# A change to a kernel

A Trainium2 kernel in raw Bass. Each change is traced through the code before it is run; then its result is given, and at the end why.

## The inputs

From the reference program:

~~~python
kernel_name = 'mk_prb_d1_jaxref_r8_5e7d71'
_drawn_inputs = setup_inputs
def setup_inputs(seed: int=0):
    np.random.seed(seed)
    _w = jnp.asarray
    def _L0_attn_setup():
        import jax, jax.numpy as jnp
        import numpy as np
        key = jax.random.key(seed)
        ks = jax.random.split(key, 5)
        B, S, D = (1, 512, 256)
        H, Dh = (16, 128)
        scale = 1.0 / np.sqrt(D).astype(np.float32)
        return {'x': jax.random.normal(ks[0], (B, S, D), dtype=jnp.float32), 'W_K': jax.random.normal(ks[1], (H, Dh, D), dtype=jnp.float32) * scale, 'W_Q': jax.random.normal(ks[2], (H, Dh, D), dtype=jnp.float32) * scale, 'W_V': jax.random.normal(ks[3], (H, Dh, D), dtype=jnp.float32) * scale, 'W_O': jax.random.normal(ks[4], (D, H * Dh), dtype=jnp.float32) * scale}
    _L0_attn_in = _L0_attn_setup()
    def _L0_ffn_setup():
        import jax, jax.numpy as jnp
        import numpy as np
        B, S, D, H = (4, 256, 256, 1024)
        def fwht(x):
            orig_shape = x.shape
            n = orig_shape[-1]
            x = x.reshape(-1, n)
            h = 1
            while h < n:
                xb = x.reshape(-1, n // (2 * h), 2, h)
                a = xb[:, :, 0, :]
                b = xb[:, :, 1, :]
                x = jnp.stack([a + b, a - b], axis=2).reshape(-1, n)
                h *= 2
            scale = jnp.asarray(1.0 / np.sqrt(n), dtype=x.dtype)
            return (x * scale).reshape(orig_shape)
        key = jax.random.key(seed)
        kx, k1, k2, k3 = jax.random.split(key, 4)
        x = jax.random.normal(kx, (B, S, D), dtype=jnp.float32)
        W1 = jax.random.normal(k1, (H, D), dtype=jnp.float32) * (1.0 / np.sqrt(D))
        W2 = jax.random.normal(k2, (D, H), dtype=jnp.float32) * (1.0 / np.sqrt(H))
        W3 = jax.random.normal(k3, (H, D), dtype=jnp.float32) * (1.0 / np.sqrt(D))
        return {'x': x, 'W1': W1, 'W2': W2, 'W3': W3}
    _L0_ffn_in = _L0_ffn_setup()
    _d = {'L0_attn_x': _L0_attn_in['x'], 'L0_attn_W_K': _L0_attn_in['W_K'], 'L0_attn_W_Q': _L0_attn_in['W_Q'], 'L0_attn_W_V': _L0_attn_in['W_V'], 'L0_attn_W_O': _L0_attn_in['W_O'], 'L0_ffn_W1': _L0_ffn_in['W1'], 'L0_ffn_W2': _L0_ffn_in['W2'], 'L0_ffn_W3': _L0_ffn_in['W3']}
    _x0 = _d['L0_attn_x']
    _d['L0_attn_x'] = jax.random.normal(jax.random.fold_in(jax.random.key(seed), 1), (1, 2048, 256), dtype=_x0.dtype)
    del _x0
    return _d
def setup_inputs(seed=0):
    import zlib
    import numpy as np
    out = dict(_drawn_inputs(seed))
    spreads = {}
    factors = {}
    for name, (base, spread) in spreads.items():
        noise = np.random.default_rng([zlib.crc32(name.encode()), seed]).standard_normal(out[name].shape)
        drawn = base * np.exp(spread * noise) if base else spread * noise
        out[name] = jnp.asarray(drawn.astype(out[name].dtype))
    for name, factor in factors.items():
        out[name] = (out[name] * factor).astype(out[name].dtype)
    return out
~~~

## The kernel

This version passes the check below. Parts that the changes do not touch are left out, as marked.

~~~python
from contextlib import ExitStack
import concourse.bass as bass
from concourse import mybir
F32 = mybir.dt.float32
F32R = mybir.dt.float32r
BF16 = mybir.dt.bfloat16
ALU = mybir.AluOpType
ACT = mybir.ActivationFunctionType
AX_X = mybir.AxisListType.X
P = 128
BANK = 512
CHUNK_Q = 256
EPS = 1e-5
def attention_ffn_kernel(nc, x, w_heads, w1t, w3t, w2t, hadamard, out):
    S, D = x.shape
    HEADS = w_heads.shape[0]
    HID = w1t.shape[2]
    KD = D // P
    TILES = S // P
    QUARTERS = S // BANK
    PER_Q = BANK // P
    HT = HID // P
    CHUNKS = S // CHUNK_Q
    SCALE = float(P) ** -0.5
    HAD_SCALE = float(HID) ** -0.5
    assert D == 256 and S == 2048 and HT == 8 and KD == 2
    def banks_of(j):
# ... lines 28 to 33 stand in the diff
        return 2 * (j % 2) if j < 8 else 0
    with ExitStack() as ctx:
        def sb(name, shape, dt):
            return ctx.enter_context(nc.sbuf_tensor(name, shape, dt))
        def sem(name):
            return ctx.enter_context(nc.semaphore(name))
        ps = ctx.enter_context(nc.psum_tensor("ps", [P, 8 * BANK], F32))
        def bank(b, lo=0, hi=BANK):
            return ps[:, b * BANK + lo:b * BANK + hi]
        TRANS, Z, WOUT = 4, 6, 7
        acc = sb("acc", [P, TILES, D], F32)
        xt_hi = sb("xt_hi", [P, KD, S], F32R)
        xt_lo = sb("xt_lo", [P, KD, S], F32R)
        ident = sb("ident", [P, P], F32)
        ident_bf = sb("ident_bf", [P, P], BF16)
        ones = sb("ones", [P, 1], F32)
        mask_bf = sb("mask_bf", [P, P], BF16)
        k_hi, k_lo = sb("k_hi", [P, S], F32R), sb("k_lo", [P, S], F32R)
        q_hi, q_lo = sb("q_hi", [P, S], F32R), sb("q_lo", [P, S], F32R)
        v_hi, v_lo = sb("v_hi", [P, S], F32R), sb("v_lo", [P, S], F32R)
        pt_hi = sb("pt_hi", [P, 2 * TILES * CHUNK_Q], F32R)
        pt_lo = sb("pt_lo", [P, 2 * TILES * CHUNK_Q], F32R)
        probs = sb("probs", [P, 2, S], F32)
        z_hi, z_lo = sb("z_hi", [P, CHUNK_Q], F32R), sb("z_lo", [P, CHUNK_Q], F32R)
        w_raw = sb("w_raw", [P, 4, D], F32)
        wqkv_hi, wqkv_lo = sb("wqkv_hi", [P, 3, D], F32R), sb("wqkv_lo", [P, 3, D], F32R)
# ... lines 60 to 65 stand in the diff
        mean_var = sb("mean_var", [P, TILES, 2], F32)
        inv_var = sb("inv_var", [P, TILES], F32)
# ... lines 68 to 73 stand in the diff
        w1_hi, w3_hi, w2_hi, hid_hi = (region(pt_hi, i, 2048) for i in range(4))
        w1_lo, w3_lo, w2_lo, hid_lo = (region(pt_lo, i, 2048) for i in range(4))
        w1_raw, w3_raw = probs[:, 0, :], probs[:, 1, :]
        gate = [probs[:, 0, i * BANK:(i + 1) * BANK] for i in range(2)]
        hidden = [probs[:, 1, i * BANK:(i + 1) * BANK] for i in range(2)]
        pt_hi4 = pt_hi[:, :].rearrange("p (b t q) -> p b t q", b=2, t=TILES)
        pt_lo4 = pt_lo[:, :].rearrange("p (b t q) -> p b t q", b=2, t=TILES)
        x_loaded = [sem(f"x_loaded{i}") for i in range(QUARTERS)]
        w1_loaded, w3_loaded = sem("w1_loaded"), sem("w3_loaded")
        w2_loaded, had_loaded = sem("w2_loaded"), sem("had_loaded")
        head_loaded = sem("head_loaded")
        out_stored = sem("out_stored")
        const_ready = sem("const_ready")
        stats_done, aggr_done, eps_done, inv_done = (
            sem("stats_done"), sem("aggr_done"), sem("eps_done"), sem("inv_done"))
        rstd_done, xn_done, xn_transposed = sem("rstd_done"), sem("xn_done"), sem("xn_transposed")
        xt_hi_done, xt_lo_done = sem("xt_hi_done"), sem("xt_lo_done")
        had_product, had_copied, w2_summed = sem("had_product"), sem("had_copied"), sem("w2_summed")
        w2_hi_done, w2_lo_done = sem("w2_hi_done"), sem("w2_lo_done")
        w13_hi_done, w13_lo_done = sem("w13_hi_done"), sem("w13_lo_done")
        gate_product, up_product = sem("gate_product"), sem("up_product")
        gate_done, hidden_done = sem("gate_done"), sem("hidden_done")
        hid_hi_done, hid_lo_done = sem("hid_hi_done"), sem("hid_lo_done")
        ffn_product, ffn_added = sem("ffn_product"), sem("ffn_added")
        wqkv_split, wo_split, pool_hi = sem("wqkv_split"), sem("wo_split"), sem("pool_hi")
        projected, proj_hi, proj_lo = sem("projected"), sem("proj_hi"), sem("proj_lo")
# ... lines 100 to 120 stand in the diff
            sp.wait_ge(xn_transposed, KD * QUARTERS)
            sp.dma_start(w_raw[:, :, :], w_heads[0]).then_inc(head_loaded, 16)
            with sp.Fori(1, HEADS) as h:
                sp.wait_ge(wo_split, h)
# ... lines 125 to 131 stand in the diff
        def _(pool):
            pool.memset(ident[:, :], 0.0).then_inc(const_ready, 1)
            pool.memset(ident_bf[:, :], 0.0).then_inc(const_ready, 1)
            pool.memset(mask_bf[:, :], 0.0).then_inc(const_ready, 1)
            pool.memset(ones[:, :], 1.0).then_inc(const_ready, 1)
            pool.wait_ge(const_ready, 4)
            for t in (ident, ident_bf):
                pool.affine_select(out=t[:, :], in_=t[:, :], compare_op=ALU.not_equal, fill=1.0, base=0,
                                   pattern=[[-1, P]], channel_multiplier=1).then_inc(const_ready, 1)
            pool.affine_select(out=mask_bf[:, :], in_=mask_bf[:, :], compare_op=ALU.is_ge,
                               fill=-1e10 * SCALE, base=0, pattern=[[-1, P]],
                               channel_multiplier=1).then_inc(const_ready, 1)
            pool.wait_ge(had_copied, 2)
            src, dst = w2_b, w2_a
            for r in range(3):
                w = D << r
                s = src[:, :].rearrange("p (g two w) -> p g two w", two=2, w=w)
                d = dst[:, :].rearrange("p (g two w) -> p g two w", two=2, w=w)
                if r:
                    pool.wait_ge(w2_summed, 2 * r)
                pool.tensor_tensor(d[:, :, 0, :], s[:, :, 0, :], s[:, :, 1, :], ALU.add).then_inc(w2_summed, 1)
                pool.tensor_tensor(d[:, :, 1, :], s[:, :, 0, :], s[:, :, 1, :], ALU.subtract
                                   ).then_inc(w2_summed, 1)
                src, dst = dst, src
            def split_qkv():
                pool.tensor_tensor(wqkv_hi[:, :, :], w_raw[:, 0:3, :], ones[:, :].to_broadcast([P, 3, D]), ALU.mult).then_inc(pool_hi, 1)
            def split_qkv_lo():
                pool.tensor_tensor(wqkv_lo[:, :, :], w_raw[:, 0:3, :], wqkv_hi[:, :, :].bitcast(F32),
                                   ALU.subtract).then_inc(wqkv_split, 1)
            def split_wo():
                pool.tensor_tensor(wo_hi[:, :], w_raw[:, 3, :], ones[:, :].to_broadcast([P, D]), ALU.mult).then_inc(pool_hi, 1)
            def split_wo_lo():
                pool.tensor_tensor(wo_lo[:, :], w_raw[:, 3, :], wo_hi[:, :].bitcast(F32),
                                   ALU.subtract).then_inc(wo_split, 1)
            pool.wait_ge(head_loaded, 16)
            split_qkv()
            pool.wait_ge(pool_hi, 1)
            split_qkv_lo()
# ... lines 170 to 185 stand in the diff
                act.wait_ge(had_product, 2 * i + 2)
                act.activation(w2_b[:, i * 1024:(i + 1) * 1024], ps[:, i * 1024:(i + 1) * 1024], ACT.Copy,
                               scale=HAD_SCALE).then_inc(had_copied, 1)
            for c in range(QUARTERS):
                act.wait_ge(inv_done, c + 1)
                act.activation(rstd[:, c * PER_Q:(c + 1) * PER_Q], inv_var[:, c * PER_Q:(c + 1) * PER_Q],
                               ACT.Sqrt).then_inc(rstd_done, 1)
            for c in range(QUARTERS):
                for k in range(KD):
                    act.wait_ge(xn_transposed, KD * c + k + 1)
                    act.copy(xt_hi[:, k, c * BANK:(c + 1) * BANK], bank(TRANS + 2 * (c % 2) + k)
                             ).then_inc(xt_hi_done, 1)
            act.wait_ge(w1_loaded, 16)
            act.copy(w1_hi, w1_raw).then_inc(w13_hi_done, 1)
            act.wait_ge(w3_loaded, 16)
            act.copy(w3_hi, w3_raw).then_inc(w13_hi_done, 1)
            act.wait_ge(w13_lo_done, 2)
            act.wait_ge(w2_summed, 6)
            act.copy(w2_hi, w2_a[:, :]).then_inc(w2_hi_done, 1)
            def hidden_to_hi(c, t):
                act.wait_ge(hidden_done, HT * c + t + 1 + G_FREE)
                act.copy(hid_hi[:, (t % 4) * BANK:(t % 4 + 1) * BANK], hidden[t % 2]).then_inc(hid_hi_done, 1)
            with act.Fori(0, QUARTERS) as c:
                for t in range(HT):
                    act.wait_ge(gate_product, HT * c + t + 1)
                    act.activation(gate[t % 2], bank(2 * (t % 2)), ACT.Silu).then_inc(gate_done, 1)
                    if t >= 1:
                        hidden_to_hi(c, t - 1)
                hidden_to_hi(c, HT - 1)
            def project(hh, first, last):
                for i in range(first, last):
# ... lines 217 to 223 stand in the diff
                    n = min(4, j + 1 - 4 * g)
                    at = TB[j] + g
                    act.wait_ge(transposed, HEAD_BANKS * h + at + 1)
# ... lines 227 to 258 stand in the diff
        @block.vector
        def _(dve):
            def normalize(c):
                dve.wait_ge(rstd_done, c + 1)
                if c:
                    dve.wait_ge(xn_transposed, KD * c)
                for t in range(PER_Q):
                    i = c * PER_Q + t
                    dve.tensor_scalar(xn[:, t, :], acc[:, i, :], mean_var[:, i, 0:1], rstd[:, i:i + 1],
                                      ALU.subtract, ALU.mult).then_inc(xn_done, 1)
            def xt_to_lo(c):
                for k in range(KD):
                    dve.wait_ge(xt_hi_done, KD * c + k + 1)
                    sl = slice(c * BANK, (c + 1) * BANK)
                    dve.tensor_tensor(xt_lo[:, k, sl], bank(TRANS + 2 * (c % 2) + k),
                                      xt_hi[:, k, sl].bitcast(F32), ALU.subtract).then_inc(xt_lo_done, 1)
            for c in range(QUARTERS):
                q = slice(c * PER_Q, (c + 1) * PER_Q)
                dve.wait_ge(x_loaded[c], 16)
                for t in range(PER_Q):
                    dve.bn_stats(stats[:, t, :], acc[:, c * PER_Q + t, :]).then_inc(stats_done, 1)
                dve.wait_ge(stats_done, PER_Q * (c + 1))
                for t in range(PER_Q):
                    dve.bn_aggr(mean_var[:, c * PER_Q + t, :], stats[:, t, :]).then_inc(aggr_done, 1)
                dve.wait_ge(aggr_done, PER_Q * (c + 1))
                dve.tensor_scalar(inv_var[:, q], mean_var[:, q, 1], EPS, None, ALU.add).then_inc(eps_done, 1)
                dve.wait_ge(eps_done, c + 1)
                dve.reciprocal(inv_var[:, q], inv_var[:, q]).then_inc(inv_done, 1)
            for c in range(QUARTERS):
# ... lines 288 to 292 left out
            xt_to_lo(QUARTERS - 1)
# ... lines 294 to 296 left out
            dve.memset(bank_max[:, 1, :], 0.0).then_inc(hidden_done, G_FREE)
            dve.memset(bank_max[:, 2, :], 0.0).then_inc(hid_lo_done, G_FREE)
            dve.memset(bank_max[:, 0, :], 0.0).then_inc(ffn_added, 1)
            dve.wait_ge(w2_hi_done, 1)
            dve.tensor_tensor(w2_lo, w2_a[:, :], w2_hi.bitcast(F32), ALU.subtract).then_inc(w2_lo_done, 1)
            def hidden_to_lo(c, t):
                sl = slice((t % 4) * BANK, (t % 4 + 1) * BANK)
                dve.wait_ge(hid_hi_done, HT * c + t + 1)
                dve.tensor_tensor(hid_lo[:, sl], hidden[t % 2], hid_hi[:, sl].bitcast(F32),
                                  ALU.subtract).then_inc(hid_lo_done, 1)
            with dve.Fori(0, QUARTERS) as c:
                for t in range(HT):
                    dve.wait_ge(up_product, HT * c + t + 1)
                    dve.wait_ge(gate_done, HT * c + t + 1)
                    dve.wait_ge(hid_lo_done, HT * c + t - 1 + G_FREE)
                    dve.tensor_tensor(hidden[t % 2], gate[t % 2], bank(2 * (t % 2) + 1), ALU.mult
                                      ).then_inc(hidden_done, 1)
                    if t >= 1:
                        hidden_to_lo(c, t - 1)
                hidden_to_lo(c, HT - 1)
                for t in range(PER_Q):
                    a = acc[:, bass.ds(c * PER_Q + t, 1), :].rearrange("p a d -> p (a d)")
                    dve.wait_ge(ffn_product, PER_Q * c + t + 1)
                    dve.tensor_tensor(a, bank(TRANS + t, 0, D), a, ALU.add).then_inc(ffn_added, 1)
# ... lines 321 to 327 stand in the diff
                    hi, lo = ((k_hi, k_lo), (q_hi, q_lo), (v_hi, v_lo))[which]
# ... lines 329 to 352 stand in the diff
                    at = TB[j] + g
                    dve.wait_ge(p_hi_done, HEAD_BANKS * h + at + 1)
                    where = (slice(None), (j // 2) % 2, slice(4 * g, 4 * g + n), slice((j % 2) * P, (j % 2 + 1) * P))
                    dve.tensor_tensor(pt_lo4[where], bank(TRANS + at % 2, 0, n * P).rearrange("p (t q) -> p t q", q=P),
                                      pt_hi4[where].bitcast(F32), ALU.subtract).then_inc(p_lo_done, 1)
                def z_to_lo(c):
                    dve.wait_ge(z_hi_done, CHUNKS * h + c + 1)
# ... lines 360 to 406 stand in the diff
        @block.tensor
        def _(pe):
            def mm3(dst, a, b, start, stop):
                pe.matmul(dst, a[0], b[0], start=start, stop=False, skip_group_check=True)
                pe.matmul(dst, a[0], b[1], start=False, stop=False, skip_group_check=True)
                return pe.matmul(dst, a[1], b[0], start=False, stop=stop, skip_group_check=True)
            pe.wait_ge(had_loaded, 16)
            pe.wait_ge(w2_loaded, 16)
            for i in range(4):
                pe.matmul(bank(i), had, w2_a[:, i * BANK:(i + 1) * BANK], start=True, stop=True
                          ).then_inc(had_product, 1)
            pe.wait_ge(const_ready, 7)
            for c in range(QUARTERS):
                pe.wait_ge(xn_done, PER_Q * (c + 1))
                if c >= 2:
                    pe.wait_ge(xt_lo_done, KD * (c - 1))
                for k in range(KD):
                    for t in range(PER_Q):
                        ins = pe.transpose(bank(TRANS + 2 * (c % 2) + k, t * P, (t + 1) * P),
                                           xn[:, t, k * P:(k + 1) * P], ident[:, :])
                    ins.then_inc(xn_transposed, 1)
            pe.wait_ge(xt_lo_done, KD * QUARTERS)
            pe.wait_ge(w13_lo_done, 2)
            pe.wait_ge(w2_lo_done, 1)
            def down(c, t):
                pe.wait_ge(hid_lo_done, HT * c + t + 1 + G_FREE)
                if t == 0:
                    pe.wait_ge(ffn_added, PER_Q * c + 1)
                for q in range(PER_Q):
                    sl = slice((t % 4) * BANK + q * P, (t % 4) * BANK + (q + 1) * P)
                    ins = mm3(bank(TRANS + q, 0, D), (hid_hi[:, sl], hid_lo[:, sl]),
                              (w2_hi[:, t * D:(t + 1) * D], w2_lo[:, t * D:(t + 1) * D]), t == 0, t == HT - 1)
                    if t == HT - 1:
                        ins.then_inc(ffn_product, 1)
            with pe.Fori(0, QUARTERS) as c:
                for t in range(HT):
                    pe.wait_ge(hidden_done, HT * c + t - 1 + G_FREE)
                    for b, hi, lo, done in ((0, w1_hi, w1_lo, gate_product), (1, w3_hi, w3_lo, up_product)):
                        for k in range(KD):
                            sl = slice(k * HID + t * P, k * HID + (t + 1) * P)
                            xs = (xt_hi[:, k, bass.ds(c * BANK, BANK)], xt_lo[:, k, bass.ds(c * BANK, BANK)])
                            ins = mm3(bank(2 * (t % 2) + b), (hi[:, sl], lo[:, sl]), xs, k == 0, k == KD - 1)
                        ins.then_inc(done, 1)
                    if t >= 2:
                        down(c, t - 2)
                down(c, HT - 2)
                down(c, HT - 1)
# ... lines 454 to 483 stand in the diff
                    diagonal = b == banks_of(j) - 1
                    ins = mm3(dst, (q_hi[:, qs], q_lo[:, qs]), (k_hi[:, ks], k_lo[:, ks]), True, not diagonal)
                    if diagonal:
                        ins = pe.matmul(bank(first_bank(j) + b, n - P, n), ident_bf[:, :], mask_bf[:, :],
                                        start=False, stop=True, skip_group_check=True)
# ... lines 489 to 502 stand in the diff
                        if i % 4 == 0 or i == first:
                            pe.wait_ge(p_lo_done, HEAD_BANKS * h + TB[2 * c + 1] + i // 4 + 1 + T_FREE)
                        lo = P if i == 2 * c + 1 else 0
                        ks = slice(i * P, (i + 1) * P)
                        ins = mm3(bank(Z, lo, CHUNK_Q), (v_hi[:, ks], v_lo[:, ks]),
                                  (pt_hi4[:, c % 2, i, lo:CHUNK_Q], pt_lo4[:, c % 2, i, lo:CHUNK_Q]),
                                  i == 0, i == 2 * c + 1)
                    if last == 2 * c + 2:
# ... lines 511 to 517 stand in the diff
                        qs = slice(t * P, (t + 1) * P)
# ... lines 519 to 535 stand in the diff
                    if s >= 5 and s % 2:
                        output((s - 5) // 2)
                    part = []
                    if s >= 3 and s % 2:
                        c = (s - 3) // 2
                        part = [(c, 0, (c + 1) // 2), (c, (c + 1) // 2, c + 1)]
# ... lines 542 to 564 stand in the diff
def kernel(L0_attn_x, L0_attn_W_K, L0_attn_W_Q, L0_attn_W_V, L0_attn_W_O, L0_ffn_W1, L0_ffn_W2, L0_ffn_W3):
    import numpy as np
    import concourse.bacc as bacc
    from concourse.bass_utils import run_bass_kernel_spmd
    x = np.ascontiguousarray(L0_attn_x)[0]
    heads, dh, d = L0_attn_W_Q.shape
    hid = L0_ffn_W1.shape[0]
    def by_model(w):
        return np.asarray(w).T.reshape(d // P, P, -1).transpose(1, 0, 2)
    def head_weights(w):
        return np.asarray(w).transpose(0, 2, 1).reshape(heads, d // P, P, dh).transpose(0, 2, 1, 3).reshape(
            heads, P, -1)
    w_o = np.asarray(L0_attn_W_O).T.reshape(heads, dh, d)
    h128 = np.array([[1 - 2 * (bin(i & j).count("1") & 1) for j in range(P)] for i in range(P)], np.float32)
    arrays = {
        "x": x,
        "w_heads": np.ascontiguousarray(np.stack(
            [head_weights(L0_attn_W_Q), head_weights(L0_attn_W_K), head_weights(L0_attn_W_V), w_o], axis=2)),
        "w1t": np.ascontiguousarray(by_model(L0_ffn_W1)),
        "w3t": np.ascontiguousarray(by_model(L0_ffn_W3)),
        "w2t": np.ascontiguousarray(np.asarray(L0_ffn_W2).T.reshape(hid // P, P, d).transpose(1, 0, 2)),
        "hadamard": h128,
    }
    nc = bacc.Bacc("TRN2", target_bir_lowering=False, num_devices=1)
# ... lines 589 to 594 left out
~~~

## The check

Each version is built for the chip and then run in the instruction-level simulator with its race detector on. The run must end, and the outputs must be finite and agree with the reference within bounds. A version can fail by a data race, a semaphore race, a deadlock, NaN or inf, wrong values, a read of memory that it has not written, or a refusal by the build. The simulator fills memory that was never written with NaN and refuses most reads of bytes that still belong to an earlier tile.

## Change 1, to the kernel above

~~~diff
--- before.py
+++ after.py
@@ -28,6 +28,13 @@
         return j // PER_Q + 1
     TB = [sum(banks_of(i) for i in range(j)) for j in range(TILES + 1)]
     HEAD_BANKS = TB[TILES]
+    def exps_of(j):
+        return 1 if banks_of(j) <= 2 else 2
+    def maxima_of(j):
+        n = banks_of(j)
+        return [(0, 2)] + [(b, b + 1) for b in range(2, n)] if n > 2 else [(b, b + 1) for b in range(n)]
+    EX = [sum(exps_of(i) for i in range(j)) for j in range(TILES + 1)]
+    MX = [sum(len(maxima_of(i)) for i in range(j)) for j in range(TILES + 1)]
     def first_bank(j):
         if j < 4:
             return j
@@ -60,6 +67,7 @@
         wo_hi, wo_lo = sb("wo_hi", [P, D], F32R), sb("wo_lo", [P, D], F32R)
         bank_max = sb("bank_max", [P, TILES, 4], F32)
         neg_max = sb("neg_max", [P, TILES], F32)
+        row_part = sb("row_part", [P, TILES, 2], F32)
         row_sum = sb("row_sum", [P, TILES], F32)
         row_rcp = sb("row_rcp", [P, TILES], F32)
         stats = sb("stats", [P, PER_Q, 6], F32)
@@ -68,6 +76,7 @@
         rstd = sb("rstd", [P, TILES], F32)
         w2_a, w2_b = sb("w2_a", [P, HT * D], F32), sb("w2_b", [P, HT * D], F32)
         had = w2_b[:, HT * D - P:HT * D]
+        share = w2_a[:, 0:4 * D].rearrange("p (b t d) -> p b t d", b=2, t=2)
         xn = w_raw
         def region(t, at, n):
             return t[:, at * 2048:at * 2048 + n]
@@ -100,21 +109,26 @@
         scored, maxed, negmaxed, exped = sem("scored"), sem("maxed"), sem("negmaxed"), sem("exped")
         transposed, p_hi_done, p_lo_done = sem("transposed"), sem("p_hi_done"), sem("p_lo_done")
         z_product, z_hi_done, z_lo_done = sem("z_product"), sem("z_hi_done"), sem("z_lo_done")
-        wo_product, rcp_done, out_added = sem("wo_product"), sem("rcp_done"), sem("out_added")
+        wo_product, rcp_done, summed = sem("wo_product"), sem("rcp_done"), sem("summed")
+        shared, out_added = sem("shared"), sem("out_added")
         PROJ = 3 * QUARTERS
         G_FREE = 2
         T_FREE = 2
         Z_FREE = 1
         W_FREE = 1
+        SHARE_FREE = 2
+        V_STEPS = [(2 * QUARTERS, 2 * QUARTERS + 2), (2 * QUARTERS + 2, 2 * QUARTERS + 3),
+                   (2 * QUARTERS + 3, PROJ)]
+        def proj_bank(i):
+            return i % QUARTERS if i < 2 * QUARTERS else (Z, WOUT)[i % 2]
         block = ctx.enter_context(nc.Block())
         @block.sync
         def _(sp):
             x_v = x.rearrange("(c t p) d -> c p t d", p=P, t=PER_Q)
             out_v = out.rearrange("(c t p) d -> c p t d", p=P, t=2)
-            sp.dma_start(acc[:, 0:PER_Q, :], x_v[0]).then_inc(x_loaded[0], 16)
             sp.dma_start(had, hadamard).then_inc(had_loaded, 16)
             sp.dma_start(w2_a[:, :], w2t.rearrange("p t d -> p (t d)")).then_inc(w2_loaded, 16)
-            for c in range(1, QUARTERS):
+            for c in range(QUARTERS):
                 sp.dma_start(acc[:, c * PER_Q:(c + 1) * PER_Q, :], x_v[c]).then_inc(x_loaded[c], 16)
             sp.dma_start(w1_raw, w1t.rearrange("p k h -> p (k h)")).then_inc(w1_loaded, 16)
             sp.dma_start(w3_raw, w3t.rearrange("p k h -> p (k h)")).then_inc(w3_loaded, 16)
@@ -125,7 +139,7 @@
                 sp.dma_start(w_raw[:, :, :], w_heads[bass.ds(h, 1)].rearrange("a p c d -> (a p) c d")
                              ).then_inc(head_loaded, 16)
             for c in range(CHUNKS):
-                sp.wait_ge(out_added, W_FREE + CHUNKS * (HEADS - 1) + c + 1)
+                sp.wait_ge(out_added, SHARE_FREE + CHUNKS * (HEADS - 1) + c + 1)
                 sp.dma_start(out_v[c], acc[:, 2 * c:2 * c + 2, :]).then_inc(out_stored, 16)
             sp.wait_ge(out_stored, 16 * CHUNKS)
         @block.gpsimd
@@ -170,16 +184,25 @@
             split_wo()
             pool.wait_ge(pool_hi, 2)
             split_wo_lo()
-            with pool.Fori(1, HEADS) as h:
-                pool.wait_ge(head_loaded, 16 * h + 16)
-                pool.wait_ge(projected, PROJ * h)
+            def add_outputs(h):
+                for c in range(CHUNKS):
+                    pool.wait_ge(shared, CHUNKS * h + c + 1 + W_FREE)
+                    pool.tensor_tensor(acc[:, 2 * c:2 * c + 2, :], share[:, c % 2, :, :],
+                                       acc[:, 2 * c:2 * c + 2, :], ALU.add).then_inc(out_added, 1)
+            pool.wait_ge(ffn_added, PER_Q * QUARTERS + 1)
+            pool.memset(share[:, 0, 0, 0:4], 0.0).then_inc(out_added, SHARE_FREE)
+            with pool.Fori(0, HEADS - 1) as h:
+                pool.wait_ge(head_loaded, 16 * h + 32)
+                pool.wait_ge(projected, PROJ * h + PROJ)
                 split_qkv()
-                pool.wait_ge(pool_hi, 2 * h + 1)
+                pool.wait_ge(pool_hi, 2 * h + 3)
                 split_qkv_lo()
-                pool.wait_ge(wo_product, CHUNKS * h)
+                add_outputs(h)
+                pool.wait_ge(wo_product, CHUNKS * h + CHUNKS)
                 split_wo()
-                pool.wait_ge(pool_hi, 2 * h + 2)
+                pool.wait_ge(pool_hi, 2 * h + 4)
                 split_wo_lo()
+            add_outputs(HEADS - 1)
         @block.scalar
         def _(act):
             for i in range(2):
@@ -217,7 +240,7 @@
                     which, b = i // QUARTERS, i % QUARTERS
                     dst = (k_hi, q_hi, v_hi)[which]
                     act.wait_ge(projected, PROJ * hh + i + 1)
-                    act.activation(dst[:, b * BANK:(b + 1) * BANK], bank(b), ACT.Copy,
+                    act.activation(dst[:, b * BANK:(b + 1) * BANK], bank(proj_bank(i)), ACT.Copy,
                                    scale=SCALE if which == 1 else 1.0).then_inc(proj_hi, 1)
             def head(h, last):
                 def p_to_hi(j, g):
@@ -227,32 +250,53 @@
                     act.copy(pt_hi4[:, (j // 2) % 2, 4 * g:4 * g + n, (j % 2) * P:(j % 2 + 1) * P],
                              bank(TRANS + at % 2, 0, n * P).rearrange("p (t q) -> p t q", q=P)
                              ).then_inc(p_hi_done, 1)
+                def exponentials(j):
+                    L, at = (j + 1) * P, first_bank(j) * BANK
+                    for e in range(exps_of(j)):
+                        lo, hi = e * 2 * BANK, min(L, (e + 1) * 2 * BANK)
+                        if e == 0:
+                            act.wait_ge(negmaxed, TILES * h + j + 1)
+                        act.activation(probs[:, j % 2, lo:hi], ps[:, at + lo:at + hi], ACT.Exp,
+                                       bias=neg_max[:, j:j + 1], accum_out=row_part[:, j, e:e + 1]
+                                       ).then_inc(exped, 1)
                 def z_to_hi(c):
                     act.wait_ge(z_product, CHUNKS * h + c + 1)
                     act.copy(z_hi[:, :], bank(Z, 0, CHUNK_Q)).then_inc(z_hi_done, 1)
-                for s in range(TILES + 1):
+                def output(c):
+                    act.wait_ge(rcp_done, CHUNKS * h + c + 1)
+                    act.wait_ge(out_added, CHUNKS * h + c - 1 + SHARE_FREE)
+                    act.wait_ge(wo_product, CHUNKS * h + c + 1)
+                    for t in range(2):
+                        j = 2 * c + t
+                        ins = act.activation(share[:, c % 2, t, :], bank(WOUT, t * D, (t + 1) * D), ACT.Copy,
+                                             scale=row_rcp[:, j:j + 1])
+                    ins.then_inc(shared, 1)
+                for s in range(TILES):
                     if s >= 5 and s % 2:
                         z_to_hi((s - 5) // 2)
                     nt = banks_of(s - 1) if s else 0
-                    if s == TILES and not last:
-                        project(h + 1, 0, 2 * QUARTERS)
                     for g in range(min(nt, 3)):
                         p_to_hi(s - 1, g)
-                    if s < TILES:
-                        L, b0 = (s + 1) * P, first_bank(s)
-                        act.wait_ge(negmaxed, TILES * h + s + 1)
-                        act.activation(probs[:, s % 2, 0:L], ps[:, b0 * BANK:b0 * BANK + L], ACT.Exp,
-                                       bias=neg_max[:, s:s + 1], accum_out=row_sum[:, s:s + 1]
-                                       ).then_inc(exped, 1)
+                    exponentials(s)
+                    if s < 3:
+                        project(h, *V_STEPS[s])
+                    if s >= 5 and s % 2:
+                        output((s - 5) // 2)
                     for g in range(3, nt):
                         p_to_hi(s - 1, g)
                 z_to_hi(CHUNKS - 2)
-                if last:
-                    z_to_hi(CHUNKS - 1)
-                else:
-                    z_to_hi(CHUNKS - 1)
-                    project(h + 1, 2 * QUARTERS, PROJ)
-            project(0, 0, PROJ)
+                p_to_hi(TILES - 1, 0)
+                p_to_hi(TILES - 1, 1)
+                if not last:
+                    project(h + 1, 0, QUARTERS)
+                p_to_hi(TILES - 1, 2)
+                output(CHUNKS - 2)
+                p_to_hi(TILES - 1, 3)
+                z_to_hi(CHUNKS - 1)
+                if not last:
+                    project(h + 1, QUARTERS, 2 * QUARTERS)
+                output(CHUNKS - 1)
+            project(0, 0, 2 * QUARTERS)
             with act.Fori(0, HEADS - 1) as h:
                 head(h, False)
             head(HEADS - 1, True)
@@ -321,7 +365,7 @@
             dve.wait_ge(ffn_added, PER_Q * QUARTERS + 1)
             dve.memset(bank_max[:, 0, :], 0.0).then_inc(p_lo_done, T_FREE)
             dve.memset(bank_max[:, 1, :], 0.0).then_inc(z_lo_done, Z_FREE)
-            dve.memset(bank_max[:, 2, :], 0.0).then_inc(out_added, W_FREE)
+            dve.memset(bank_max[:, 2, :], 0.0).then_inc(shared, W_FREE)
             def project(hh, first, last):
                 for i in range(first, last):
                     which, b = i // QUARTERS, i % QUARTERS
@@ -329,24 +373,25 @@
                     sl = slice(b * BANK, (b + 1) * BANK)
                     dve.wait_ge(proj_hi, PROJ * hh + i + 1)
                     if which == 1:
-                        dve.scalar_tensor_tensor(out=lo[:, sl], in0=bank(b), scalar=SCALE,
+                        dve.scalar_tensor_tensor(out=lo[:, sl], in0=bank(proj_bank(i)), scalar=SCALE,
                                                  in1=hi[:, sl].bitcast(F32), op0=ALU.mult,
                                                  op1=ALU.subtract).then_inc(proj_lo, 1)
                     else:
-                        dve.tensor_tensor(lo[:, sl], bank(b), hi[:, sl].bitcast(F32),
+                        dve.tensor_tensor(lo[:, sl], bank(proj_bank(i)), hi[:, sl].bitcast(F32),
                                           ALU.subtract).then_inc(proj_lo, 1)
             def head(h, last):
-                def bank_maximum(j, b):
-                    n = min(BANK, (j + 1) * P - b * BANK)
-                    dve.wait_ge(scored, HEAD_BANKS * h + TB[j] + b + 1)
+                def maximum(j, m):
+                    b, e = maxima_of(j)[m]
                     one = banks_of(j) == 1
-                    dst = neg_max[:, j:j + 1] if one else bank_max[:, j, b:b + 1]
-                    dve.tensor_reduce(dst, bank(first_bank(j) + b, 0, n), AX_X, ALU.max,
+                    at = first_bank(j) * BANK
+                    dve.wait_ge(scored, HEAD_BANKS * h + TB[j] + e)
+                    dst = neg_max[:, j:j + 1] if one else bank_max[:, j, m:m + 1]
+                    dve.tensor_reduce(dst, ps[:, at + b * BANK:at + min(e * BANK, (j + 1) * P)], AX_X, ALU.max,
                                       negate=one).then_inc(negmaxed if one else maxed, 1)
                 def negated_maximum(j):
                     if banks_of(j) > 1:
-                        dve.wait_ge(maxed, (HEAD_BANKS - 4) * h + TB[j + 1] - 4)
-                        dve.tensor_reduce(neg_max[:, j:j + 1], bank_max[:, j, 0:banks_of(j)], AX_X, ALU.max,
+                        dve.wait_ge(maxed, (MX[TILES] - 4) * h + MX[j + 1] - 4)
+                        dve.tensor_reduce(neg_max[:, j:j + 1], bank_max[:, j, 0:len(maxima_of(j))], AX_X, ALU.max,
                                           negate=True).then_inc(negmaxed, 1)
                 def p_to_lo(j, g):
                     n = min(4, j + 1 - 4 * g)
@@ -360,47 +405,45 @@
                     dve.tensor_tensor(z_lo[:, :], bank(Z, 0, CHUNK_Q), z_hi[:, :].bitcast(F32),
                                       ALU.subtract).then_inc(z_lo_done, 1)
                 def reciprocals(c):
-                    dve.wait_ge(exped, TILES * h + 2 * c + 2)
-                    dve.reciprocal(row_rcp[:, 2 * c:2 * c + 2], row_sum[:, 2 * c:2 * c + 2]).then_inc(rcp_done, 1)
-                def add_output(c):
-                    dve.wait_ge(rcp_done, CHUNKS * h + c + 1)
-                    dve.wait_ge(wo_product, CHUNKS * h + c + 1)
-                    for t in range(2):
-                        j = 2 * c + t
-                        ins = dve.scalar_tensor_tensor(out=acc[:, j, :], in0=bank(WOUT, t * D, (t + 1) * D),
-                                                       scalar=row_rcp[:, j:j + 1], in1=acc[:, j, :],
-                                                       op0=ALU.mult, op1=ALU.add)
-                    ins.then_inc(out_added, 1)
-                for s in range(TILES + 1):
+                    j = 2 * c
+                    dve.wait_ge(exped, EX[TILES] * h + EX[j + 2])
+                    if exps_of(j) == 1:
+                        dve.reciprocal(row_rcp[:, j:j + 2], row_part[:, j:j + 2, 0]).then_inc(rcp_done, 1)
+                    else:
+                        dve.tensor_tensor(row_sum[:, j:j + 2], row_part[:, j:j + 2, 0], row_part[:, j:j + 2, 1],
+                                          ALU.add).then_inc(summed, 1)
+                        dve.wait_ge(summed, (CHUNKS // 2) * h + c - CHUNKS // 2 + 1)
+                        dve.reciprocal(row_rcp[:, j:j + 2], row_sum[:, j:j + 2]).then_inc(rcp_done, 1)
+                for s in range(TILES):
                     nt = banks_of(s - 1) if s else 0
-                    nb = banks_of(s) if s < TILES else 0
-                    c = (s - 5) // 2 if s >= 5 and s % 2 else None
-                    if s == TILES and not last:
-                        project(h + 1, 0, 2 * QUARTERS)
-                    if nb:
-                        bank_maximum(s, 0)
-                    if c is not None:
-                        z_to_lo(c)
-                        reciprocals(c)
-                    if nb > 1:
-                        bank_maximum(s, 1)
+                    parts = len(maxima_of(s))
+                    maximum(s, 0)
+                    if s >= 5 and s % 2:
+                        z_to_lo((s - 5) // 2)
+                    if parts > 1:
                         p_to_lo(s - 1, 0)
-                        for b in range(2, nb):
-                            bank_maximum(s, b)
-                    negated_maximum(s) if nb else None
-                    for g in range(1 if nb > 1 else 0, nt):
+                        for m in range(1, parts):
+                            maximum(s, m)
+                    negated_maximum(s)
+                    if s < 3:
+                        project(h, *V_STEPS[s])
+                    for g in range(1 if parts > 1 else 0, nt):
                         p_to_lo(s - 1, g)
-                    if c is not None:
-                        add_output(c)
+                    if s >= 5 and s % 2:
+                        reciprocals((s - 5) // 2)
                 z_to_lo(CHUNKS - 2)
+                p_to_lo(TILES - 1, 0)
+                p_to_lo(TILES - 1, 1)
                 reciprocals(CHUNKS - 2)
-                add_output(CHUNKS - 2)
                 reciprocals(CHUNKS - 1)
+                if not last:
+                    project(h + 1, 0, QUARTERS)
+                p_to_lo(TILES - 1, 2)
+                p_to_lo(TILES - 1, 3)
                 z_to_lo(CHUNKS - 1)
                 if not last:
-                    project(h + 1, 2 * QUARTERS, PROJ)
-                add_output(CHUNKS - 1)
-            project(0, 0, PROJ)
+                    project(h + 1, QUARTERS, 2 * QUARTERS)
+            project(0, 0, 2 * QUARTERS)
             with dve.Fori(0, HEADS - 1) as h:
                 head(h, False)
             head(HEADS - 1, True)
@@ -454,30 +497,38 @@
             def project(hh, first, last):
                 for i in range(first, last):
                     which, b = i // QUARTERS, i % QUARTERS
-                    if i >= QUARTERS:
+                    if QUARTERS <= i < 2 * QUARTERS:
                         pe.wait_ge(proj_lo, PROJ * hh + i - QUARTERS + 1)
+                    elif i == 2 * QUARTERS:
+                        pe.wait_ge(z_lo_done, CHUNKS * hh + Z_FREE)
+                    elif i == 2 * QUARTERS + 1:
+                        pe.wait_ge(shared, CHUNKS * hh + W_FREE)
+                    elif i > 2 * QUARTERS:
+                        pe.wait_ge(proj_lo, PROJ * hh + i - 1)
                     sl = slice(b * BANK, (b + 1) * BANK)
                     if which < 2:
                         w = 1 - which
                         for k in range(KD):
                             ws = slice(k * P, (k + 1) * P)
-                            ins = mm3(bank(b), (wqkv_hi[:, w, ws], wqkv_lo[:, w, ws]),
+                            ins = mm3(bank(proj_bank(i)), (wqkv_hi[:, w, ws], wqkv_lo[:, w, ws]),
                                       (xt_hi[:, k, sl], xt_lo[:, k, sl]), k == 0, k == KD - 1)
                     else:
                         for t in range(PER_Q):
                             ts = slice(b * BANK + t * P, b * BANK + (t + 1) * P)
                             for k in range(KD):
                                 ws = slice(k * P, (k + 1) * P)
-                                ins = mm3(bank(b, t * P, (t + 1) * P), (xt_hi[:, k, ts], xt_lo[:, k, ts]),
+                                ins = mm3(bank(proj_bank(i), t * P, (t + 1) * P), (xt_hi[:, k, ts], xt_lo[:, k, ts]),
                                           (wqkv_hi[:, 2, ws], wqkv_lo[:, 2, ws]), k == 0, k == KD - 1)
                     ins.then_inc(projected, 1)
             def head(h, last):
                 def scores(j, b):
-                    if b == 0:
-                        if j < 4:
-                            pe.wait_ge(proj_lo, PROJ * h + 2 * QUARTERS + j + 1)
-                        else:
-                            pe.wait_ge(exped, TILES * h + (j - 1 if j < 8 else j))
+                    if j < 4:
+                        pe.wait_ge(proj_lo, PROJ * h + QUARTERS + j + 1)
+                    elif j < 8:
+                        if b == 0:
+                            pe.wait_ge(exped, EX[TILES] * h + EX[j - 1])
+                    elif b in (0, 2):
+                        pe.wait_ge(exped, EX[TILES] * h + EX[j - 1] + min(b // 2 + 1, exps_of(j - 1)))
                     n = min(BANK, (j + 1) * P - b * BANK)
                     qs, ks = slice(j * P, (j + 1) * P), slice(b * BANK, b * BANK + n)
                     dst = bank(first_bank(j) + b, 0, n)
@@ -489,14 +540,16 @@
                     ins.then_inc(scored, 1)
                 def transposes(j, g):
                     at = TB[j] + g
-                    if g == 0:
-                        pe.wait_ge(exped, TILES * h + j + 1)
+                    if g % 2 == 0 and g // 2 < exps_of(j):
+                        pe.wait_ge(exped, EX[TILES] * h + EX[j] + g // 2 + 1)
                     pe.wait_ge(p_lo_done, HEAD_BANKS * h + at - 1 + T_FREE)
                     for i in range(4 * g, min(4 * g + 4, j + 1)):
                         ins = pe.transpose(bank(TRANS + at % 2, (i % 4) * P, (i % 4 + 1) * P),
                                            probs[:, j % 2, i * P:(i + 1) * P], ident[:, :])
                     ins.then_inc(transposed, 1)
                 def weighted_sum(c, first, last):
+                    if c == 0:
+                        pe.wait_ge(proj_lo, PROJ * h + PROJ)
                     if first == 0:
                         pe.wait_ge(z_lo_done, CHUNKS * h + c + Z_FREE)
                     for i in range(first, last):
@@ -511,7 +564,7 @@
                         ins.then_inc(z_product, 1)
                 def output(c):
                     pe.wait_ge(z_lo_done, CHUNKS * h + c + 1 + Z_FREE)
-                    pe.wait_ge(out_added, CHUNKS * h + c + W_FREE)
+                    pe.wait_ge(shared, CHUNKS * h + c + W_FREE)
                     if c == 0:
                         pe.wait_ge(wo_split, h + 1)
                     for t in range(2):
@@ -519,17 +572,15 @@
                         ins = mm3(bank(WOUT, t * D, (t + 1) * D), (z_hi[:, qs], z_lo[:, qs]),
                                   (wo_hi[:, :], wo_lo[:, :]), True, True)
                     ins.then_inc(wo_product, 1)
-                for s in range(TILES + 1):
+                for s in range(TILES):
                     nt = banks_of(s - 1) if s else 0
-                    nb = banks_of(s) if s < TILES else 0
-                    if s == TILES and not last:
-                        pe.wait_ge(wqkv_split, h + 2)
-                        pe.wait_ge(exped, TILES * h + TILES)
-                        project(h + 1, 0, 2 * QUARTERS)
+                    nb = banks_of(s)
                     for b in range(nb):
                         scores(s, b)
                         if b < min(2, nt):
                             transposes(s - 1, b)
+                    if s < 3:
+                        project(h, *V_STEPS[s])
                     rest = list(range(min(2, nt, nb), nt))
                     if rest:
                         transposes(s - 1, rest.pop(0))
@@ -542,23 +593,30 @@
                     elif s >= 4:
                         c = (s - 4) // 2
                         part = [(c, c + 1, c + 1 + (c + 1) // 2), (c, c + 1 + (c + 1) // 2, 2 * c + 2)]
-                    for n, (c, a, b) in enumerate(part):
+                    for c, a, b in part:
                         if a < b:
                             weighted_sum(c, a, b)
                         if rest:
                             transposes(s - 1, rest.pop(0))
-                    while rest:
-                        transposes(s - 1, rest.pop(0))
                 c = CHUNKS - 1
+                weighted_sum(c - 1, c, 2 * c)
+                transposes(TILES - 1, 0)
+                transposes(TILES - 1, 1)
+                if not last:
+                    pe.wait_ge(wqkv_split, h + 2)
+                    pe.wait_ge(exped, EX[TILES] * h + EX[TILES])
+                    project(h + 1, 0, QUARTERS)
+                transposes(TILES - 1, 2)
+                output(c - 1)
                 weighted_sum(c, 0, c + 1)
-                output(c - 1)
+                transposes(TILES - 1, 3)
                 weighted_sum(c, c + 1, 2 * c + 2)
                 if not last:
-                    project(h + 1, 2 * QUARTERS, PROJ)
+                    project(h + 1, QUARTERS, 2 * QUARTERS)
                 output(c)
             pe.wait_ge(wqkv_split, 1)
             pe.wait_ge(hidden_done, HT * QUARTERS + G_FREE)
-            project(0, 0, PROJ)
+            project(0, 0, 2 * QUARTERS)
             with pe.Fori(0, HEADS - 1) as h:
                 head(h, False)
             head(HEADS - 1, True)
~~~

### Trace

1. The hunks, in the diff's order.
   - `exps_of`, `maxima_of`, `EX`, `MX`: counts of exponentials and maxima per row tile.
   - New SBUF `row_part` [P,16,2]; `share` is a view of the first 1024 columns of `w2_a`.
   - Semaphores `summed` and `shared`; `SHARE_FREE`; V is projected in `V_STEPS` into banks 6 and 7 through `proj_bank`.
   - Sync: the order of the input loads; the store waits use `SHARE_FREE`.
   - Pool: `add_outputs` adds `share` into `acc`, with shifted loop counts.
   - Scalar: exponentials in two parts, `output(c)` from WOUT into `share`, a new head schedule.
   - Vector: `shared` memset, `maximum`, `reciprocals` with `summed`, no `add_output`, a new schedule.
   - Tensor: V and score waits, transposes per half, a new tail.

2. Counts. `banks_of(j)` is `j // 4 + 1`: 1 for j=0..3, 2 for 4..7, 3 for 8..11, 4 for 12..15. `exps_of` is 1 below j=8 and 2 from there, so `EX[8]`=8 and `EX[16]`=24. `maxima_of` gives 1, 2, 2 and 3 entries, so `MX[16]`=4+8+8+12=32. Tiles j<4 increment `negmaxed` directly, and `(MX[TILES] - 4) * h + MX[j + 1] - 4` removes those four. The counts agree.

3. Can `share` meet old users of `w2_a`? Pool waits `ffn_added` 17 before its memset; Vector read `w2_a` for `w2_lo` before that, and Scalar's copy precedes `w2_hi_done`, on which that read waited. Scalar's first write waits `out_added` >= 0-1+2 = 1, which only Pool's memset (+2) can meet. At c=2 it waits 3, the add of c=0, so both slots are recycled in order. GpSimd reads only SBUF here (`share`, `acc`), which keeps the Trainium skill's rule that GpSimd cannot touch PSUM. Closed.

4. Are banks 6 and 7 free for V? i=8 uses Z and waits `z_lo_done` >= 8h+1; for h=0 that is the memset placed after `ffn_added` 17, for later heads the last `z_to_lo`. i=9 uses WOUT and waits `shared` >= 8h+1, the last `output` of the previous head. i=10 waits `proj_lo` 12h+9, the end of i=8; i=11 waits 12h+10. `weighted_sum(0, ...)` waits 12h+12. Closed.

5. Score banks. scores(3) writes bank 3 after `proj_lo` 12h+8, the Q quarter that used bank 3. scores(4) writes banks 0 and 1 after `EX[3]`=3, tiles 0..2. scores(9): b=0 waits `EX[8]+1`, the exponential that read banks 0 and 1 of tile 8; b=2 waits `EX[8]+2`. The first exponential itself waits `negmaxed`, so every maximum of the tile has been read. No bank conflict appears.

6. `row_part` and `row_sum`. Tile 8 writes both columns of `row_part` before `exped` reaches `EX[10]`=12; the addition waits for that. `summed` rises by four a head, and `4 * h + c - 3` is 1 at c=4. Tiles below 8 read only column 0, which their single exponential wrote. No byte is read unwritten.

7. Early steps of the three queues. At s=0, Tensor issues scores(0), then V 8 and 9; Scalar does the exponential, then the copies; Vector does the maximum, then the low parts. At s=1, transposes(0,0) waits the exponential of tile 0, which is earlier on Scalar. At s=5, nt = banks_of(4) = 2: Scalar does `p_to_hi(4,0..1)`, exponentials(5), output(0). Vector does its `p_to_lo(4,0..1)`, then `reciprocals(0)`. Both finish, since no Scalar copy that Vector needs lies behind `output(0)`.

8. Is that still so when nt grows? Scalar's order at odd s is:
   `for g in range(min(nt, 3)): p_to_hi(s - 1, g)`, `exponentials(s)`, `output((s - 5) // 2)`, then `for g in range(3, nt): p_to_hi(s - 1, g)`.
   Vector's order is:
   `for g in range(1 if parts > 1 else 0, nt): p_to_lo(s - 1, g)`, and only then `reciprocals((s - 5) // 2)`.
   For s=7, 9 and 11, nt is 2, 3 and 3; the last Scalar loop is empty. `rcp_done` is 4 after s=11 in head 0.

9. s=13, h=0: nt = banks_of(12) = 4, c = 4. Scalar reaches `output(4)`, whose first line is `act.wait_ge(rcp_done, CHUNKS * h + c + 1)`, that is 5. `rcp_done` is incremented only in `reciprocals`, and the fifth is `reciprocals(4)` of Vector's step 13. Before it Vector must pass `p_to_lo(12, 3)`, with `dve.wait_ge(p_hi_done, HEAD_BANKS * h + at + 1)`, at = TB[12]+3.

10. TB[12] = 4+8+12 = 24, so Vector waits for `p_hi_done` 28. Scalar has issued `p_to_hi` for at = 0..26, giving 27. The 28th is `p_to_hi(12, 3)`, which stands behind `output(4)` on Scalar. `p_hi_done` is raised nowhere else in the printed code. Scalar therefore waits for Vector and Vector for Scalar. The Trainium skill describes the ScalarE and VectorE queues as strict FIFO, so neither can pass its wait.

11. Could the old placement have hidden this? The removed Vector code called `reciprocals(c)` right after `z_to_lo(c)`, before any `p_to_lo` of the step, and its consumer `add_output` was on Vector itself. The diff removes that early call. Nothing in the new step 13 issues `reciprocals(4)` earlier, and the wait does not depend on timing.

12. The tail, briefly: Vector calls both last `reciprocals` before `p_to_lo(15, 2)`, so the same knot is absent there, but head 0 does not get that far.

13. Weighing. The bank, buffer and counter checks up to s=12 closed, so no race or unwritten read was found to be met earlier. The cycle at s=13 of the first head occurs on every schedule: Scalar at `rcp_done` 5 and Vector at `p_hi_done` 28. The forecast is a deadlock.

Verdict before the run: it deadlocks (chance of passing: 2 in 100).

### Result

The version was refused by the build.

~~~text
AssertionError: ran out of SBUF while allocating tensor w2_b (dt.float32[128, 2048]); need 8192B, have 8096B (base=221248, top=229344)
  line 650, in kernel: attention_ffn_kernel(nc, *args, out)
  line 77, in attention_ffn_kernel: w2_a, w2_b = sb("w2_a", [P, HT * D], F32), sb("w2_b", [P, HT * D], F32)
  line 44, in sb: return ctx.enter_context(nc.sbuf_tensor(name, shape, dt))
~~~

## Trying a fix

The message says that w2_b needs 8192 bytes per partition and finds 229344 - 221248 = 8096, so 96 are missing. The change adds one SBUF tensor: row_part holds 16 * 2 floats, or 128 bytes; share is only a view. A repair has to free at least 96 bytes. mean_var has row_part's exact shape and dtype and is last read in normalize. The tensor queue waits for all xn_done before the feed-forward part, and the first exponential comes after that part, through negmaxed, so row_part can take mean_var's bytes. The build stopped before the deadlock of steps 9 and 10 could show: Scalar's output(4) needs rcp_done 5 ahead of p_to_hi(12, 3), while Vector's reciprocals(4) follows p_to_lo(12, 3). The same order recurs at s=15. reciprocals has to return to its place right after z_to_lo.

~~~diff
--- before.py
+++ after.py
@@ -68,9 +68,9 @@
         bank_max = sb("bank_max", [P, TILES, 4], F32)
         neg_max = sb("neg_max", [P, TILES], F32)
-        row_part = sb("row_part", [P, TILES, 2], F32)
         row_sum = sb("row_sum", [P, TILES], F32)
         row_rcp = sb("row_rcp", [P, TILES], F32)
         stats = sb("stats", [P, PER_Q, 6], F32)
         mean_var = sb("mean_var", [P, TILES, 2], F32)
+        row_part = mean_var
         inv_var = sb("inv_var", [P, TILES], F32)
         rstd = sb("rstd", [P, TILES], F32)
@@ -421,4 +421,5 @@
                     if s >= 5 and s % 2:
                         z_to_lo((s - 5) // 2)
+                        reciprocals((s - 5) // 2)
                     if parts > 1:
                         p_to_lo(s - 1, 0)
@@ -430,6 +431,4 @@
                     for g in range(1 if parts > 1 else 0, nt):
                         p_to_lo(s - 1, g)
-                    if s >= 5 and s % 2:
-                        reciprocals((s - 5) // 2)
                 z_to_lo(CHUNKS - 2)
                 p_to_lo(TILES - 1, 0)
~~~

Sharing mean_var frees 128 bytes, so w2_b fits with 32 left, as before the change. The earlier reciprocals(c) waits only for exponentials of tiles up to s - 4, which Scalar has issued in earlier steps, and, through `summed`, for Vector's own addition, so the cycle at s=13 and s=15 is gone. The tail's order holds when recounted. What remains is a risk in the changed code: Copy with a per-partition scale, accum_out into column slices of row_part, or a race in the new schedule. Chance of passing: 84 in 100.

The patched version passed the check.

The run confirms that the allocations now fit and that the new schedule ends with right values, though not on a chip. It cures both faults; neither hunk was tested alone, so the forecast deadlock was never seen in a run. The mean values are overwritten once the heads start, which no printed line minds, and the change's later place for `reciprocals` is given up. Lines 288 to 292 and 294 to 296 are left out, so that nothing in them reads `mean_var` late rests on the run and not on the print. The try says that `reciprocals` has to return to its place right after `z_to_lo`; that is too strict, since any place ahead of `p_to_lo(s - 1, 3)` on Vector, or `output` behind the last `p_to_hi` of the step on Scalar, would also break the cycle.

## Why change 1 failed

An allocation has to end at or below the allocator's top, here 229344; the message gives that rule. Without `row_part`, `w2_b` ended 32 bytes below that top; its 128 bytes are 96 too many. The second fault's rule is that of in-order queues: a wait holds back all that stands behind it, so two queues must not each wait for something that stands behind the other's wait. There the early `reciprocals(c)`, with its consumer on Vector too, had protected the lines.

On a chip. The build refuses this version, so no program exists and nothing reaches a chip.

The trace in hindsight. No step summed SBUF. Step 1 lists "New SBUF `row_part` [P,16,2]", and step 6 checks only who writes it; that 128 more bytes would fit was assumed.

The printed `sb(...)` calls, `w2_b` included, add up to 212900 bytes per partition. The Trainium skill's SBUF page leaves about 208 KiB, 212992 bytes, after the 16 KiB reserve. The raw sum is thus only 92 bytes below the limit. The message's base is 16540 bytes above the raw sum of the tensors before `w2_b`: 16384 for the reserve and 156 more, of which padding of the 4-byte `ones` may be a part. The message's top is also 32 bytes below 224 KiB (229376). Together 156 and 32 make 188 bytes, which is 96 more than the 92 that the raw sum leaves. So the sum showed extreme tightness, and the allocator's own overhead tipped it.

Steps 8 to 11 hold when recounted from the code, although no run reached that wait. Step 13 was wrong to rank the deadlock first, because allocation comes before any wait.

To carry over. When a change adds an SBUF tensor, however small, to a kernel with large fixed buffers, add up all allocations in bytes per partition. A margin of a few hundred bytes in the raw sum does not settle whether they fit, since padding and reserves count too; once those are counted, even the 32 bytes left here are enough.
